# A change to a kernel

A Trainium2 kernel in Tile for eight cores. Each change is traced through the code before it is run; then its result is given, and at the end why.

## The inputs

From the reference program:

~~~python
kernel_name = 'mk_prb_d1_jaxref_r8_bf7ebf'
~~~

The reference program's inputs, by name, type and shape, before any split over the cores:

~~~text
L0_attn_x: bfloat16 [2, 1024, 256]
L0_attn_norm_w: bfloat16 [256]
L0_attn_norm_b: bfloat16 [256]
L0_attn_x_proj_w: bfloat16 [256, 256]
L0_attn_dt_proj_w: bfloat16 [256, 128]
L0_attn_dt_proj_b: bfloat16 [256]
L0_attn_A_log: bfloat16 [256, 64]
L0_attn_D_param: bfloat16 [256]
L0_attn_out_proj_w: bfloat16 [256, 256]
L0_ffn_gate_w: bfloat16 [64, 256]
L0_ffn_gate_bias: bfloat16 [64]
L0_ffn_w_up_shared: bfloat16 [256, 512]
L0_ffn_w_down_shared: bfloat16 [512, 256]
L0_ffn_w1_experts: bfloat16 [64, 256, 128]
L0_ffn_w2_experts: bfloat16 [64, 128, 256]
~~~

## The kernel

This version passes the check below.

~~~python
import ml_dtypes
import numpy as np
import concourse.bass as bass
from concourse import mybir
dt = mybir.dt
ALU = mybir.AluOpType
AF = mybir.ActivationFunctionType
BF = dt.bfloat16
F32 = dt.float32
QUARTER = ("core_b", "hbm")
def input_shard_spec():
    return {
        "L0_attn_x": ("core_a", None, None),
        "L0_attn_dt_proj_w": (QUARTER, None),
        "L0_attn_dt_proj_b": (QUARTER,),
        "L0_attn_A_log": (QUARTER, None),
    }
def kernel(tc, ins, outs):
    with tc.manual_schedule():
        _body(tc, ins, outs)
def _body(tc, ins, outs):
    nc = tc.nc
    V, S, G, T, SY = nc.vector, nc.scalar, nc.gpsimd, nc.tensor, nc.sync
    ins = {n: t[tuple(slice(None) for _ in t.shape)] for n, t in ins.items()}
    out = outs[0][:, :, :]
    NJ, GJ = 32, 8
    J = [2 * i for i in range(8)] + [2 * i + 1 for i in range(8)] + [16 + 2 * i for i in range(8)]
    J += [16 + i for i in (1, 5, 9, 13, 3, 11, 7, 15)]
    CH = [(0, 2), (8, 2), (1, 2), (9, 2), (16, 2), (24, 2), (17, 4), (19, 4)]
    NH = 8
    DB = 6
    EPS = 1e-5
    scr_u = nc.dram_tensor("scr_u", [64, 1024], BF)[:, :]
    scr_w = nc.dram_tensor("scr_w", [64, 256], BF)[:, :]
    eye = nc.inline_tensor(np.eye(256).astype(ml_dtypes.bfloat16), name="eye256")[:, :]
    halves = nc.inline_tensor(np.kron(np.eye(2), np.ones((64, 1))).astype(np.float32), name="halves")[:, :]
    with tc.sbuf_pool(name="c", bufs=1) as P, tc.psum_pool(name="ps", bufs=1) as PS:
        def tl(name, shape, d=F32, **kw):
            return P.tile(shape, d, name=name, **kw)
        def bank(shape, d=F32, tag="hp"):
            return PS.tile(shape, d, name=tag, bufs=2 if tag == "hp" else 1)
        def two_banks():
            return PS.tile([128, 1024], F32, name="dtp", bufs=2)
        xs = tl("xs", [128, 10, 256], BF)
        x_in = ins["L0_attn_x"]
        def load_x(t0, t1):
            SY.dma_start(out=xs[:, t0:t1, :], in_=x_in[0, t0 * 128 : t1 * 128, :].rearrange("(t p) d -> p t d", p=128))
        load_x(0, 2)
        load_x(2, 4)
        xpw = tl("xpw", [128, 2, 256], BF)
        S.dma_start(out=xpw[:], in_=ins["L0_attn_x_proj_w"].rearrange("(a p) d -> p a d", p=128))
        S.preload_act_table_set("natural_log_exp_and_others")
        dtw = tl("dtw", [64, 128], BF)
        SY.dma_start(out=dtw[:], in_=ins["L0_attn_dt_proj_w"])
        vec = tl("vec", [128, 3, 2], BF)
        for i, nm in enumerate(("L0_attn_norm_w", "L0_attn_norm_b")):
            S.dma_start(out=vec[:, i, :], in_=ins[nm].rearrange("(p k) -> p k", k=2))
        alog = tl("alog", [64, 64], BF)
        S.dma_start(out=alog[:], in_=ins["L0_attn_A_log"])
        dtbr = tl("dtbr", [1, 64], BF)
        S.dma_start(out=dtbr[:], in_=ins["L0_attn_dt_proj_b"].unsqueeze(0))
        load_x(4, 8)
        pid = SY.partition_id()
        q = pid % 4
        seq = tl("seq", [128, 2, 64], BF)
        SY.dma_start(out=seq[:], in_=eye[:, bass.ds(q * 64, 64)].rearrange("(p k) m -> p k m", k=2))
        mine = tl("mine", [128, 1])
        SY.dma_start(out=mine[:], in_=halves[:, bass.ds(pid // 4, 1)])
        SY.dma_start(out=xs[:, 8:10, :],
                     in_=x_in[0, bass.ds(q * 256, 256), :].rearrange("(t p) d -> p t d", p=128))
        ones = tl("ones", [128, 128], BF)
        G.memset(ones[:], 1.0)
        ident = tl("ident", [128, 128], BF)
        G.affine_select(out=ident[:], in_=ones[:], pattern=[[-1, 128]], compare_op=ALU.is_equal,
                        fill=0.0, base=0, channel_multiplier=1)
        wps = PS.tile([128, 128], F32, name="hp", bufs=2)
        def dummies(n):
            for i in range(n):
                T.matmul(wps[:], lhsT=ones[:], rhs=ones[:], start=True, stop=True)
        dummies(30)
        lneps = tl("lneps", [128, 3])
        G.memset(lneps[:, 2:3], 1e-37)
        G.memset(lneps[:, 0:1], EPS * EPS)
        G.memset(lneps[:, 1:2], EPS)
        ident2 = tl("ident2", [128, 64], BF)
        G.tensor_add(out=ident2[:], in0=ident[:, 0:64], in1=ident[:, 64:128])
        sel = tl("sel", [128, 32, 2, 64], BF)
        for dh in range(2):
            G.tensor_copy(out=sel[:, :, dh, :],
                          in_=ident2[:, dh * 32 : dh * 32 + 32].unsqueeze(2).to_broadcast([128, 32, 64]))
        vecf = tl("vecf", [128, 3, 2])
        G.tensor_copy(out=vecf[:, 0:2], in_=vec[:, 0:2])
        alogd = tl("alogd", [64, 2, 64], BF)
        G.tensor_copy(out=alogd[:], in_=alog[:].unsqueeze(1).to_broadcast([64, 2, 64]))
        st = tl("st", [128, 10, 6])
        mv = tl("mv", [128, 10, 2])
        rr = tl("rr", [128, 8])
        r1 = tl("r1", [128, 2])
        Brep = tl("Brep", [128, 1024], BF)
        dth = tl("dth", [128, 2, 256], BF)
        uT = tl("uT", [128, 2, 256], BF)
        xhat = tl("ub", [128, 8, 256], BF, bufs=3)
        xnT = tl("wbc", [128, 2, 1024], BF, bufs=2)
        dtwT = tl("dtwT", [128, 64], BF)
        GT = tl("GT", [128, 2, 64], BF)
        xpB = tl("xpB", [128, 2, 2, 64], BF)
        xpC = tl("xpC", [128, 2, 2, 64], BF)
        Asc = tl("Asc", [128, 32])
        def bn(*ts):
            for t in ts:
                V.bn_stats(out=st[:, t, :], in_=xs[:, t, :])
        def aggr(*ts):
            for t in ts:
                V.bn_aggr(out=mv[:, t, :], in_=st[:, t, :])
        def rstd(t0, t1):
            rh = rr[:, t0:t1]
            S.activation(rh, mv[:, t0:t1, 1], AF.Ln, scale=1.0 + EPS, bias=lneps[:, 0:1])
            S.activation(rh, rh, AF.Exp, scale=-0.5)
        def normal(t, E=V):
            E.tensor_scalar(out=xhat[:, t, :], in0=xs[:, t, :], scalar1=mv[:, t, 0:1], scalar2=rr[:, t : t + 1],
                            op0=ALU.subtract, op1=ALU.mult)
        def xpose(h, c, k, ps):
            for t in range(2):
                T.transpose(ps[:, t * 128 : (t + 1) * 128], xhat[:, h * 4 + c * 2 + t, k::2], ident[:])
        def xn(on_act, h, c, k, ps):
            o = xnT[:, k, h * 512 + c * 256 : h * 512 + c * 256 + 256]
            if on_act:
                S.activation(o, ps, AF.Identity, scale=vecf[:, 0, k : k + 1], bias=vecf[:, 1, k : k + 1])
            else:
                V.tensor_scalar(out=o, in0=ps, scalar1=vecf[:, 0, k : k + 1], scalar2=vecf[:, 1, k : k + 1],
                                op0=ALU.mult, op1=ALU.add)
        def halves_mm(tag, w, h, row=None):
            ps = bank([128, 256], tag=tag)
            for hb in range(2):
                if row is not None:
                    T.matmul(ps[hb * 64 : hb * 64 + 64, :], lhsT=row, rhs=ones[0:1, :].unsqueeze(1).to_broadcast([1, 2, 128]),
                             start=True, stop=False)
            for hb in range(2):
                c0 = h * 512 + hb * 256
                for k in range(2):
                    T.matmul(ps[hb * 64 : hb * 64 + 64, :], lhsT=w[:, k, :], rhs=xnT[:, k, c0 : c0 + 256],
                             start=k == 0 and row is None, stop=k == 1)
            return ps
        zcs = {}
        def sp_abs(h, zps):
            zc = zcs[h] = tl("zc", [128, 256], F32, bufs=2)
            S.activation(zc[:], zps[:], AF.Abs)
        def sp_act(h):
            zc = zcs[h]
            S.activation(zc[:], zc[:], AF.Exp, scale=-1.0)
            S.activation(zc[:], zc[:], AF.Ln, bias=1.0)
        def sp_max(h, zps):
            V.scalar_tensor_tensor(out=dth[:, h, :], in0=zps[:], scalar=0.0, in1=zcs[h][:], op0=ALU.max, op1=ALU.add)
        def make_u(h, xqp):
            V.tensor_mul(out=uT[:, h, :], in0=xqp[:], in1=dth[:, h, :])
            for hb in range(2):
                store_u(h, hb, SY)
        def store_u(h, hb, E):
            c0 = h * 512 + hb * 256
            E.dma_start(out=scr_u[:, c0 : c0 + 256], in_=uT[hb * 64 : hb * 64 + 64, h, :])
        def b_mm(h):
            bps = bank([128, 512])
            for k in range(2):
                T.matmul(bps[:], lhsT=xpB[:, k].rearrange("p a b -> p (a b)"), rhs=xnT[:, k, h * 512 : h * 512 + 512],
                         start=k == 0, stop=k == 1)
            return bps
        def b_act(h, bps):
            S.activation(Brep[:, h * 512 : h * 512 + 512], bps[:], AF.Copy)
        ubs = {}
        def new_u(c):
            ubs[c] = tl("ub", [128, 4, 1024], BF, bufs=3)
        def load_u(c, sl=slice(0, 1024), i0=0, i1=4, dhs=(0, 1)):
            n, d0 = sl.stop - sl.start, CH[c][0] + i0 * CH[c][1]
            for dh in dhs:
                SY.dma_start(out=ubs[c][dh * 64 : dh * 64 + 64, i0:i1, sl],
                             in_=scr_u[dh * 32 + d0 : dh * 32 + CH[c][0] + (i1 - 1) * CH[c][1] + 1 : CH[c][1], sl]
                             .unsqueeze(0).to_broadcast([64, i1 - i0, n]))
        def load_tile_u(t, sl):
            for dh in range(2):
                SY.dma_start(out=u_of(t)[dh * 64 : dh * 64 + 64, sl],
                             in_=scr_u[dh * 32 + J[t], sl].unsqueeze(0).to_broadcast([64, sl.stop - sl.start]))
        def u_of(t):
            return ubs[t // 4][:, (J[t] - CH[t // 4][0]) // CH[t // 4][1]]
        def spread(ps, src, j, h):
            n = 512 if h is None else 256
            for hb in range(2):
                rhs = src[hb * 64 : hb * 64 + 64].rearrange("p h t -> p (h t)") if h is None else src[hb * 64 : hb * 64 + 64, h, :]
                T.matmul(ps[:, hb * 512 : hb * 512 + n],
                         lhsT=sel[hb * 64 : hb * 64 + 64, J[j]].rearrange("p a b -> p (a b)"),
                         rhs=rhs, start=True, stop=True)
        dAs, dbs, pu = {}, {}, {}
        def half_front(j, h, on_pe):
            ps = two_banks()
            spread(ps, dth, j, h)
            if on_pe:
                pu[j, h] = two_banks()
                spread(pu[j, h], uT, j, h)
            dA = dAs[j, h] = tl("dA", [128, 1024], F32, bufs=4)
            S.activation(dA[:, 0:512].rearrange("p (b t) -> p b t", b=2),
                         ps[:].rearrange("p (b t) -> p b t", b=2)[:, :, 0:256], AF.Exp, scale=Asc[:, J[j] : J[j] + 1])
        def half_db(j, h, on_dve=False):
            db = dbs[j, h] = tl("dbx", [128, 1024], BF, bufs=DB)
            sl = slice(h * 512, h * 512 + 512)
            if (j, h) in pu:
                V.tensor_mul(out=db[:, 0:512].rearrange("p (b t) -> p b t", b=2),
                             in0=pu[j, h][:].rearrange("p (b t) -> p b t", b=2)[:, :, 0:256],
                             in1=Brep[:, sl].rearrange("p (b t) -> p b t", b=2))
            else:
                (V if on_dve else G).tensor_mul(out=db[:, 0:512], in0=u_of(j)[:, sl], in1=Brep[:, sl])
        def half_scan(j, h, hg):
            V.tensor_tensor_scan(out=hg[:, j % GJ, h * 512 : h * 512 + 512], data0=dAs[j, h][:, 0:512],
                                 data1=dbs[j, h][:, 0:512], initial=hg[:, j % GJ, 511:512] if h else 0.0,
                                 op0=ALU.mult, op1=ALU.add)
        def front(j):
            ps = two_banks()
            spread(ps, dth, j, None)
            dA = dAs[j] = tl("dA", [128, 1024], F32, bufs=4)
            S.activation(dA[:].rearrange("p (h b t) -> p h b t", h=2, b=2),
                         ps[:].rearrange("p (b h t) -> p h b t", h=2, b=2), AF.Exp, scale=Asc[:, J[j] : J[j] + 1])
            db = dbs[j] = tl("dbx", [128, 1024], BF, bufs=DB)
            G.tensor_mul(out=db[:], in0=u_of(j), in1=Brep[:])
        def scan(j, hg):
            V.tensor_tensor_scan(out=hg[:, j % GJ, :], data0=dAs[j][:], data1=dbs[j][:], initial=0.0,
                                 op0=ALU.mult, op1=ALU.add)
        ps = bank([128, 64], BF, tag="yp")
        T.transpose(ps[:], dtw[:], ident[0:64, 0:64])
        dummies(9)
        bn(0, 1)
        aggr(0, 1)
        rstd(0, 2)
        S.activation(dtwT[:], ps[:], AF.Copy)
        gps = bank([128, 2, 64], tag="acc")
        for k in range(2):
            T.matmul(gps[:, k, :], lhsT=xpw[:, 0, k::2], rhs=dtwT[:], start=True, stop=True)
        pbc = bank([128, 2, 128], BF, tag="yp")
        for k in range(2):
            T.transpose(pbc[:, k, :], xpw[:, 1, k::2], ident[:])
        bn(2, 3)
        aggr(2, 3)
        normal(0)
        normal(1)
        rstd(2, 4)
        normal(2)
        normal(3)
        S.activation(GT[:], gps[:], AF.Copy)
        S.activation(xpB[:], pbc[:, :, 0:64].unsqueeze(2).to_broadcast([128, 2, 2, 64]), AF.Copy)
        xps = [[bank([128, 256], BF) for k in range(2)], [two_banks()[:].bitcast(BF)[:, 0:256] for k in range(2)]]
        for c in range(2):
            for k in range(2):
                xpose(0, c, k, xps[c][k])
        for c in range(2):
            for k in range(2):
                xn(k == 0, 0, c, k, xps[c][k][:, :])
        bn(4, 5, 6, 7)
        aggr(4, 5, 6, 7)
        S.activation(xpC[:], pbc[:, :, 64:128].unsqueeze(2).to_broadcast([128, 2, 2, 64]), AF.Copy)
        zps0 = halves_mm("acc", GT, 0, dtbr[:])
        aps = bank([128, 64])
        T.matmul(aps[:], lhsT=alogd[:].rearrange("p a b -> p (a b)"), rhs=ident[0:64, 0:64], start=True, stop=True)
        sp_abs(0, zps0)
        S.activation(Asc[0:64, :], aps[0:64, 0:32], AF.Exp)
        S.activation(Asc[64:128, :], aps[64:128, 32:64], AF.Exp)
        G.tensor_scalar_mul(out=Asc[:], in0=Asc[:], scalar1=-1.0)
        sp_act(0)
        rstd(4, 8)
        xqp0 = halves_mm("yp", seq, 0)
        bps0 = b_mm(0)
        b_act(0, bps0)
        sp_max(0, zps0)
        w1s, w2s, wbs = {}, {}, {}
        ROOTED = (5,)
        def load_wbc(c, parts=1):
            w = wbs[c] = tl("wbc", [128, 16, 256], BF, bufs=2)
            n = 16 // parts
            es = [e for e in range(0, 16, n) if c * 4 + e // 4 + 1 not in ROOTED or n > 4]
            for e in es:
                SY.dma_start(out=w[:, e : e + n],
                             in_=scr_w[c * 16 + e : c * 16 + e + n, :].unsqueeze(0).to_broadcast([128, n, 256]))
        def load_w1(c, e0=0, e1=8):
            if e0 == 0:
                w1s[c] = tl("w1", [128, 8, 256], BF, bufs=4)
            SY.dma_start(out=w1s[c][:, e0:e1],
                         in_=ins["L0_ffn_w1_experts"][c * 8 + e0 : c * 8 + e1].rearrange("e (p k) i -> p e (k i)", k=2))
        def load_w2(c, e0=0, e1=8):
            if e0 == 0:
                w2s[c] = tl("w2", [128, 8, 256], BF, bufs=4)
            SY.dma_start(out=w2s[c][:, e0:e1],
                         in_=ins["L0_ffn_w2_experts"][c * 8 + e0 : c * 8 + e1].rearrange("e p d -> p e d"))
        def load_experts(c):
            load_w1(c)
            load_w2(c)
        gw = tl("gw", [64, 256], BF)
        SY.dma_start(out=gw[:], in_=ins["L0_ffn_gate_w"])
        gb = tl("gb", [128, 64], BF)
        SY.dma_start(out=gb[:], in_=ins["L0_ffn_gate_bias"].unsqueeze(0).to_broadcast([128, 64]))
        wo = tl("wo", [128, 2, 256], BF)
        SY.dma_start(out=wo[:], in_=ins["L0_attn_out_proj_w"].rearrange("(a p) d -> p a d", p=128))
        SY.dma_start(out=vec[:, 2, :], in_=ins["L0_attn_D_param"].rearrange("(p k) -> p k", k=2))
        load_w1(0)
        make_u(0, xqp0)
        wup = tl("wup", [128, 2, 512], BF)
        wdn = tl("wdn", [128, 4, 256], BF)
        mvo = tl("mvo", [128, 2, 2])
        SY.dma_start(out=mvo[:], in_=mv[:, bass.ds(q * 2, 2), :])
        for c in range(2):
            new_u(c)
        nmr = tl("nmr", [128, 2])
        identf = tl("identf", [128, 128], F32)
        G.tensor_copy(out=identf[:], in_=ident[:])
        Wc = tl("Wc", [128, 4, 512], BF)
        G.memset(Wc[:].bitcast(F32), 0.0)
        xn1T = tl("xn1T", [128, 2, 256], BF)
        xn1 = tl("xn1", [128, 2, 256], F32)
        xn1Tf = tl("xn1Tf", [128, 2, 256], F32)
        gwT = tl("gwT", [128, 2, 64], F32)
        sc = tl("scb", [128, 2, 64], F32, bufs=2)
        sb = tl("scb", [128, 2, 64], F32, bufs=2)
        rw = tl("rw", [128, 2, 64], BF)
        def router_s():
            S.activation(r1[:], mvo[:, :, 1], AF.Ln, bias=lneps[:, 1:2])
            S.activation(r1[:], r1[:], AF.Exp, scale=-0.5)
            G.tensor_mul(out=nmr[:], in0=mvo[:, :, 0], in1=r1[:])
            G.tensor_scalar_mul(out=nmr[:], in0=nmr[:], scalar1=-1.0)
        def router_a():
            for t in range(2):
                S.activation(xn1[:, t, :], xs[:, 8 + t, :], AF.Identity, scale=r1[:, t : t + 1], bias=nmr[:, t : t + 1])
        def router_b():
            ps = bank([128, 128], BF)
            for k in range(2):
                T.transpose(ps[:, k * 64 : (k + 1) * 64], gw[:, k::2], ident[0:64, 0:64])
            S.activation(gwT[:].rearrange("p a b -> p (a b)"), ps[:], AF.Copy)
            for k in range(2):
                ps = bank([128, 256])
                for t in range(2):
                    T.transpose(ps[:, t * 128 : (t + 1) * 128], xn1[:, t, k::2], identf[:])
                S.activation(xn1Tf[:, k, :], ps[:], AF.Copy)
            G.tensor_copy(out=xn1T[:], in_=xn1Tf[:])
        def router_l():
            lps = bank([128, 2, 64])
            for t in range(2):
                for k in range(2):
                    T.matmul(lps[:, t, :], lhsT=xn1Tf[:, k, t * 128 : (t + 1) * 128], rhs=gwT[:, k, :],
                             start=k == 0, stop=k == 1)
            S.activation(sc[:], lps[:], AF.Exp, scale=-1.0)
            S.activation(sc[:], sc[:], AF.Ln, bias=1.0)
            S.activation(sc[:], sc[:], AF.Exp, scale=-1.0)
        def router_c():
            m8 = tl("gwT", [128, 16, 8], F32)
            V.tensor_add(out=sb[:], in0=sc[:], in1=gb[:].unsqueeze(1).to_broadcast([128, 2, 64]))
            yield
            for t in range(2):
                for g in range(8):
                    V.max(out=m8[:, t * 8 + g, :], in_=sb[:, t, g * 8 : g * 8 + 8])
                yield
            gs = tl("gs", [128, 2, 8], F32)
            V.tensor_add(out=gs[:].rearrange("p a b -> p (a b)"), in0=m8[:, :, 0], in1=m8[:, :, 1])
            yield
            g8 = tl("g8", [128, 2, 8], F32)
            t8 = tl("t8", [128, 2, 8], F32)
            mk = tl("mk", [128, 2, 8], F32)
            ms = tl("identf", [128, 2, 64], F32)
            for t in range(2):
                V.max(out=g8[:, t, :], in_=gs[:, t, :])
            yield
            V.tensor_tensor(out=mk[:], in0=gs[:], in1=g8[:, :, 3:4].to_broadcast([128, 2, 8]), op=ALU.is_lt)
            yield
            V.scalar_tensor_tensor(out=ms[:].rearrange("p t (a b) -> p (t a) b", b=8),
                                   in0=mk[:].rearrange("p t a -> p (t a)").unsqueeze(2).to_broadcast([128, 16, 8]),
                                   scalar=-1e30, in1=sb[:].rearrange("p t (a b) -> p (t a) b", b=8),
                                   op0=ALU.mult, op1=ALU.add)
            yield
            for t in range(2):
                V.max(out=t8[:, t, :], in_=ms[:, t, :])
            yield
            sm = tl("ssum", [128, 2], F32)
            for t in range(2):
                V.scalar_tensor_tensor(out=ms[:, t, :], in0=ms[:, t, :], scalar=t8[:, t, 5:6], in1=sc[:, t, :],
                                       op0=ALU.is_ge, op1=ALU.mult, accum_out=sm[:, t : t + 1])
            yield
            V.tensor_scalar_add(out=sm[:], in0=sm[:], scalar1=1e-20)
            yield
            V.reciprocal(out=sm[:], in_=sm[:])
            yield
            V.scalar_tensor_tensor(out=rw[:], in0=ms[:], scalar=2.5, in1=sm[:].unsqueeze(2).to_broadcast([128, 2, 64]),
                                   op0=ALU.mult, op1=ALU.mult)
            yield
        def router_d(sqw):
            wps = bank([64, 256], BF)
            for t in range(2):
                T.transpose(wps[:, t * 128 : (t + 1) * 128], rw[:, t, :], ident[:])
            wT = tl("wT", [64, 256], BF)
            S.activation(wT[:], wps[:], AF.Copy)
            S.activation(sqw[:], rw[:], AF.Ln, bias=lneps[:, 2:3])
            S.activation(sqw[:], sqw[:], AF.Exp, scale=0.5)
            load_u(3, dhs=(0,))
            SY.dma_start(out=scr_w, in_=wT[:])
            load_u(3, dhs=(1,))
            load_wbc(0, 2)
            load_experts(3)
        def c_weights():
            cps = bank([128, 64])
            for k in range(2):
                T.matmul(cps[:], lhsT=xpC[:, k].rearrange("p a b -> p (a b)"), rhs=xnT[:, k, 0:64],
                         start=k == 0, stop=k == 1)
            for dh in range(2):
                p = slice(dh * 64, dh * 64 + 64)
                S.activation(Wc[p, :, dh * 16 : dh * 16 + 496 : 33], cps[p, :].rearrange("p (a s) -> p a s", a=4), AF.Copy)
        hg = tl("hg", [128, GJ, 1024], BF, bufs=2)
        def hscan(j, h):
            half_scan(j, h, hg)
        def xn_act(c):
            ps = bank([128, 2, 256], BF)
            for k in range(2):
                xpose(1, c, k, ps[:, k, :])
            for k in range(2):
                xn(True, 1, c, k, ps[:, k, :])
        half_front(0, 0, True)
        normal(4)
        normal(5)
        normal(6, G)
        normal(7, G)
        half_db(0, 0)
        hscan(0, 0)
        xn_act(0)
        half_front(1, 0, True)
        half_db(1, 0)
        xn_act(1)
        hscan(1, 0)
        router_s()
        load_w2(0, 0, 4)
        load_tile_u(3, slice(0, 512))
        load_u(1, slice(0, 512), 0, 2)
        load_u(1, slice(0, 512), 2, 4)
        load_w2(0, 4, 8)
        zps1 = halves_mm("acc", GT, 1, dtbr[:])
        sp_abs(1, zps1)
        sp_act(1)
        half_front(2, 0, True)
        half_db(2, 0)
        xqp1 = halves_mm("yp", seq, 1)
        bps1 = b_mm(1)
        sp_max(1, zps1)
        make_u(1, xqp1)
        b_act(1, bps1)
        hscan(2, 0)
        load_w1(1)
        load_u(0, slice(512, 1024), 1)
        load_u(1, slice(512, 1024))
        SY.dma_start(out=wup[:], in_=ins["L0_ffn_w_up_shared"].rearrange("(p k) i -> p k i", k=2))
        SY.dma_start(out=wdn[:], in_=ins["L0_ffn_w_down_shared"].rearrange("(b p) d -> p b d", p=128))
        new_u(2)
        load_u(2)
        load_w2(1)
        load_experts(2)
        half_front(3, 0, False)
        half_db(3, 0)
        half_front(4, 0, False)
        half_db(4, 0)
        hscan(3, 0)
        router_a()
        half_front(5, 0, False)
        half_db(5, 0)
        hscan(4, 0)
        half_front(6, 0, False)
        half_db(6, 0)
        hscan(5, 0)
        half_front(7, 0, False)
        half_db(7, 0)
        half_front(0, 1, True)
        router_b()
        half_front(1, 1, False)
        half_db(1, 1)
        router_l()
        hscan(6, 0)
        half_db(0, 1)
        rc = router_c()
        hscan(7, 0)
        c_weights()
        zb = tl("wo", [128, 512], BF)
        ys = [tl(f"ys{g}", [128, 16, 128], BF) for g in range(2)]
        own = tl("xn1", [128, 4, 64, 2], BF)
        zall = tl("zall", [128, 8, 512], BF)
        WoTp = tl("xn1Tf", [128, 2, 2, 256], BF)
        WoTD = tl("xpw", [128, 2, 256], BF)
        state = {"first": True}
        def accumulate(lhsT, rhs, last):
            for t in range(2):
                T.matmul(acc[:, t, :], lhsT=lhsT(t), rhs=rhs, start=state["first"] and t == 0, stop=last,
                         skip_group_check=True)
            state["first"] = False
        def parts_of(c):
            return 4 if any(4 * c < f <= 4 * c + 4 for f in ROOTED) else 1
        ON_POOL = (2, 4, 7, 9, 11, 13)
        rs, ss, avs = {}, {}, {}
        later = []
        pairs = [64, 66] + list(range(0, 64, 2))
        NP, NQ = len(pairs), len(pairs) // 2
        def pair_up(p):
            e0 = pairs[p]
            f, t = p // 2, p % 2
            if t == 0:
                rs[f] = tl("r", [128, 4, 256], BF, bufs=2)
            if e0 < 64 and e0 % 8 == 6 and e0 // 8 + 4 < 8:
                later.append((load_w1, e0 // 8 + 4))
            if f in ROOTED:
                q0 = pairs[2 * f]
                hp = bank([128, 4, 128])
                for k in range(2):
                    T.matmul(hp[:], lhsT=xn1T[:, k, t * 128 : (t + 1) * 128],
                             rhs=w1s[q0 // 8][:, q0 % 8 : q0 % 8 + 4, k * 128 : (k + 1) * 128], start=k == 0, stop=k == 1)
                rt = rs[f][:].rearrange("p a b -> p (a b)").rearrange("p (t e i) -> p t e i", t=2, e=4)
                for e in range(4):
                    S.activation(rt[:, t, e, :], hp[:, e, :], AF.Relu, scale=sqw[:, t, q0 + e : q0 + e + 1])
                return
            hp = bank([128, 2, 256])
            for i in range(2):
                for k in range(2):
                    if e0 < 64:
                        lw = w1s[e0 // 8][:, e0 % 8 + i, k * 128 : (k + 1) * 128]
                    else:
                        lw = wup[:, k, (e0 - 64 + i) * 128 : (e0 - 63 + i) * 128]
                    T.matmul(hp[:, i, :], lhsT=lw, rhs=xn1T[:, k, :], start=k == 0, stop=k == 1)
            S.activation(rs[p // 2][:, p % 2 * 2 : p % 2 * 2 + 2, :], hp[:], AF.Relu)
        def quad_sq(f):
            s = ss[f] = tl("s", [128, 4, 256], BF, bufs=4)
            src = rs[f]
            if f in ROOTED:
                rt = src[:].rearrange("p a b -> p (a b)").rearrange("p (t e i) -> p t e i", t=2, e=4)
                src = bank([128, 4, 256], BF)
                for t in range(2):
                    for e in range(4):
                        T.transpose(src[:, e, t * 128 : (t + 1) * 128], rt[:, t, e, :], ident[:])
            S.activation(s[:], src[:], AF.Square)
        def quad_mul(f, on_pool):
            avs[f] = ss[f]
            e0 = pairs[2 * f]
            if e0 < 64:
                if f not in ROOTED:
                    a = avs[f] = tl("a", [128, 4, 256], BF, bufs=3)
                    (G if on_pool else V).tensor_mul(out=a[:], in0=ss[f][:], in1=wbs[e0 // 16][:, e0 % 16 : e0 % 16 + 4, :])
                if e0 % 16 == 12 and e0 // 16 + 2 < 4:
                    later.append((lambda c: load_wbc(c, parts_of(c)), e0 // 16 + 2))
        def pair_down(p):
            a, e0 = avs[p // 2], pairs[p]
            for i in range(2):
                rhs = w2s[e0 // 8][:, e0 % 8 + i, :] if e0 < 64 else wdn[:, e0 - 64 + i, :]
                accumulate(lambda t: a[:, p % 2 * 2 + i, t * 128 : (t + 1) * 128], rhs, False)
            if e0 < 64 and e0 % 8 == 6 and e0 // 8 + 4 < 8:
                later.append((load_w2, e0 // 8 + 4))
        def y_part(yp, hg, s0, s1):
            o = yp[:].rearrange("p (j k) -> p j k", k=16)
            for i in range(s0, s1):
                for a in range(4):
                    T.matmul(o[a * 32 : a * 32 + 32], lhsT=Wc[:, a, i * 32 : i * 32 + 32], rhs=hg[:, :, a * 16 + i :: 64],
                             start=i == 0, stop=i == 15, skip_group_check=True)
        wop = tl("uT", [128, 2, 2, 128], BF)
        def out_weights():
            G.tensor_copy(out=vecf[:, 2], in_=vec[:, 2])
            for k in range(2):
                ps = bank([128, 2, 128], BF)
                for a in range(2):
                    T.transpose(ps[:, a, :], wo[:, a, k::2], ident[:])
                S.activation(WoTD[:, k, :], ps[:].rearrange("p a b -> p (a b)"), AF.Copy, scale=vecf[:, 2, k : k + 1])
            for a in range(2):
                for dh in range(2):
                    G.tensor_copy(out=wop[:, a, dh, :].rearrange("p (g q j) -> p g q j", g=2, q=4),
                                  in_=wo[:, a, :].rearrange("p (q h g j) -> p h g q j", q=4, h=2, g=2)[:, dh])
        def turn_weights(g):
            for dh in range(2):
                ps = bank([128, 2, 128], BF)
                for a in range(2):
                    for b in range(2):
                        T.transpose(ps[b * 64 : b * 64 + 64, a, :], wop[:, a, dh, g * 64 : g * 64 + 64], ident[:])
                S.activation(WoTp[:, g, dh, :], ps[:].rearrange("p a b -> p (a b)"), AF.Copy,
                             scale=1.0 if g else mine[:, 0:1])
        sends = [(0, 8), (8, 16), (16, 24), (24, 31), (31, 32)]
        NS = len(sends)
        with tc.collective(replica_groups=[list(range(8))], shared_outs=[ys[0][:], ys[1][:], zall[:]], sems=NS + 1) as cc:
            incs = {}
            dests = [[(0, 0, 2, 8)], [(0, 1, 2, 8)], [(1, 0, 2, 8)], [(1, 1, 4, 4), (1, 3, 8, 2), (1, 7, 16, 1)],
                     [(1, 15, 16, 1)]]
            def send(i, tb):
                incs[i] = 0
                r0 = 0
                for g, p0, step, n in dests[i]:
                    incs[i] += cc.remote_dma_broadcast_einops(
                        ys[g][p0::step].rearrange("p k f -> p (k f)"), tb[r0 : r0 + n * 16, :],
                        remote_sem=cc.sems[i], repeat="R (j k) f -> S (R j) (k f)", sizes={"k": 16})
                    r0 += n * 16
            n_up = n_sq = n_mul = n_down = 0
            acc = None
            LA = 3
            def advance(want, last=False):
                nonlocal n_up, n_sq, n_mul, n_down
                while n_up < min(want, NP) or last and n_down < NP:
                    if n_up < NP:
                        pair_up(n_up)
                        n_up += 1
                    if n_sq < NQ and (n_up > 2 * n_sq + 2 or n_up == NP):
                        quad_sq(n_sq)
                        n_sq += 1
                    if n_mul < n_sq - (0 if n_sq == NQ else mul_lag):
                        quad_mul(n_mul, n_mul in ON_POOL)
                        n_mul += 1
                    for _ in range(2 if n_mul == NQ else 1):
                        if n_down < 2 * (n_mul - (0 if n_mul == NQ else 1)):
                            pair_down(n_down)
                            n_down += 1
            mul_lag, FLUSH = 2, 20
            PAIRED = (1, 3, 4, 5, 6, 7)
            for j in range(NH):
                if j + 2 < NH:
                    half_front(j + 2, 1, False)
                    half_db(j + 2, 1, j + 2 == NH - 1)
                else:
                    front(j + 2)
                if j == 2:
                    acc = PS.tile([128, 2, 256], F32, name="acc", bufs=1)
                if j in PAIRED:
                    advance(n_up + 1)
                if j == 4:
                    assert next(rc, None) is None
                    new_u(3)
                    sqw = tl("gwT", [128, 2, 64], F32)
                    router_d(sqw)
                hscan(j, 1)
                if j == 0:
                    out_weights()
                if j == 2:
                    turn_weights(0)
                for _ in range((0, 4, 5, 4)[j] if j < 4 else 0):
                    next(rc, None)
            new_u(4)
            load_u(4)
            load_wbc(1, parts_of(1))
            front(NH + 2)
            n_front = NH + 3
            yq = []
            waiting, turning, turned = [], [], {}
            yq.append([hg, 0, 0, None])
            def y_work(n):
                if not yq:
                    return
                it = yq[0]
                hg_, i, r0, yp = it
                m = (sends[i][1] - sends[i][0]) * 16
                if r0 == 0:
                    yp = it[3] = PS.tile([128, m], F32, name="yp", bufs=1) if i < NS - 1 else bank([128, m])
                it[2] = r1 = min(16, r0 + n)
                y_part(yp, hg_, r0, r1)
                if r1 == 16:
                    yb = tl("zc", [128, m], BF, bufs=2)
                    if i == NS - 1:
                        V.tensor_copy(out=yb[:], in_=yp[:])
                    else:
                        S.activation(yb[:], yp[:], AF.Copy)
                    turning.append((i, m, yb))
                    yq.pop(0)
            def turn(i, m, yb):
                tb = tl("scb", [m, 128], BF, bufs=2)
                tp = bank([m, 128], BF)
                T.transpose(tp[:], yb[:], ident[:])
                o = tb[:].rearrange("p (a s d) -> p a d s", d=2, a=4)
                ti = tp[:].rearrange("p (a d s) -> p a d s", d=2, a=4)
                if i < NS - 1:
                    S.activation(o, ti, AF.Copy)
                else:
                    V.tensor_copy(out=o, in_=ti)
                waiting.append((i, tb))
                turned[i] = j
            def warm(n):
                wps = two_banks()
                for i in range(n):
                    T.matmul(wps[:, 0:512], lhsT=ident[:], rhs=hg[:, 0, 0:512], start=i == 0, stop=i == n - 1)
            for j in range(NH, NJ - 1):
                if j % GJ == 0:
                    hg = tl("hg", [128, GJ, 1024], BF, bufs=2)
                if j == NH + FLUSH + 1:
                    S.activation(zb[:], acc[:].rearrange("p a b -> p (a b)"), AF.Copy)
                ahead = min(NJ - 1, j + (3 if j < NH + 15 else 2))
                while n_front <= ahead:
                    front(n_front)
                    n_front += 1
                if j == NH + FLUSH + 1:
                    incz = cc.remote_dma_broadcast_einops(zall[:], zb[:], remote_sem=cc.sems[NS], repeat="R p c -> S p R c")
                if j % 4 == 2 and j // 4 + 3 < 8:
                    new_u(j // 4 + 3)
                    load_u(j // 4 + 3)
                scan(j, hg)
                for f, c in [later.pop(0) for _ in range(len(later))]:
                    f(c)
                while waiting and j >= turned[waiting[0][0]] + (1 if waiting[0][0] == 2 else 3):
                    send(*waiting.pop(0))
                advance(6 + -(-(j - NH + 1) * (NP - 6) // FLUSH), j == NH + FLUSH)
                if j == NH + 2:
                    for k in range(2):
                        accumulate(lambda t: xn1T[:, k, t * 128 : (t + 1) * 128], WoTD[:, k, :], False)
                    T.matmul(acc[:], lhsT=ident[:], rhs=xs[:, 8:10, :], start=False, stop=False, skip_group_check=True)
                if j == NH + 14:
                    for i in range(2):
                        cc.wait_inc(cc.sems[i], incs[i], acquire=[ys[0][:]])
                    SY.dma_start(out=own[:].rearrange("p k t d -> p (k t d)"),
                                 in_=ys[0][:].rearrange("p k f -> p (k f)")[:, bass.ds(q * 512, 512)])
                if j == NH + 18:
                    for dh in range(2):
                        accumulate(lambda t: own[:, 2 * t : 2 * t + 2].rearrange("p k t d -> p (k t) d")[:, :, dh], WoTp[:, 0, dh, :], False)
                while turning:
                    turn(*turning.pop(0))
                if j == NJ - 2:
                    turn_weights(1)
                    warm(4)
                y_work(8)
                if j % GJ == GJ - 1:
                    yq.append([hg, j // GJ, 0, None])
            yq.append([hg[:, 0 : GJ - 1, :], 3, 0, None])
            scan(NJ - 1, hg)
            y_work(16)
            warm(2)
            turn(*turning.pop(0))
            while waiting:
                send(*waiting.pop(0))
            yq.append([hg[:, GJ - 1 : GJ, :], 4, 0, None])
            y_work(16)
            warm(1)
            turn(*turning.pop(0))
            send(*waiting.pop(0))
            cc.wait_inc(cc.sems[NS], incz, acquire=[zall[:]])
            last = [two_banks() for b in range(2)]
            ops = [[PS.tile([128, 512], F32, name=n, bufs=2 if n == "hp" else 1)[:] for n in ns] for ns in (("acc", "hp"), ("yp", "hp"))]
            for c in (1, 3):
                ops.insert(c, [last[b][:, c // 2 * 512 : c // 2 * 512 + 512] for b in range(2)])
            for c in (1, 3, 0, 2):
                T.matmul(ops[c][0], lhsT=ident[:], rhs=zall[:, c, :], start=True, stop=False, skip_group_check=True)
            for i in range(2, NS):
                cc.wait_inc(cc.sems[i], incs[i], acquire=[ys[1][:]])
        def tail_mm(c, i):
            for dh in range(2):
                for b in range(2):
                    p, t0 = slice(b * 64, b * 64 + 64), (c * 2 + i) * 128
                    T.matmul(ops[c][b][:, i * 256 : i * 256 + 256],
                             lhsT=ys[1][p].rearrange("p k (t d) -> p (k t) d", d=2)[:, t0 : t0 + 128, dh],
                             rhs=WoTp[p, 1, dh, :], start=b == 1 and dh == 0, stop=dh == 1, skip_group_check=True)
        obs = {}
        def tail_out(n, c, i):
            if c not in obs:
                obs[c] = tl("s", [128, 2, 2, 256], BF, bufs=4)
            o = obs[c][:, :, i]
            sl = slice(i * 256, i * 256 + 256)
            S.activation(o[:, 0], ops[c][0][:, sl], AF.Copy)
            V.tensor_add(out=o[:, 1], in0=ops[c][1][:, sl], in1=zall[:, 4 + c, sl])
            if n < 6:
                tail_store(c, i, (SY, G, SY, SY, G, SY)[n])
        def tail_store(c, i, E):
            t0 = c * 256 + i * 128
            E.dma_start(out=out[:, t0 : t0 + 128, :].rearrange("b p d -> p b d"), in_=obs[c][:, :, i])
        units = ((1, 0), (0, 0), (2, 0), (1, 1), (0, 1), (2, 1), (3, 0), (3, 1))
        for n in range(3):
            tail_mm(*units[n])
        for n, (c, i) in enumerate(units):
            tail_out(n, c, i)
            if n + 3 < 8:
                tail_mm(*units[n + 3])
        for n in (6, 7):
            tail_store(*units[n], (S, SY)[n - 6])
~~~

## The check

Each version is built for the chip and then run in the instruction-level simulator with its race detector on. The run must end, and the outputs must be finite and agree with the reference within bounds. A version can fail by a data race, a semaphore race, a deadlock, NaN or inf, wrong values, a read of memory that it has not written, or a refusal by the build. The simulator fills memory that was never written with NaN and refuses most reads of bytes that still belong to an earlier tile. Tile gives a tile its slot at its first write; tiles of one tag take their slots in the order in which the code first writes them, while other ready work may be reordered; a deadlock over slots is found when the kernel is built.

## Change 1, to the kernel above

~~~diff
--- before.py
+++ after.py
@@ -547,11 +547,11 @@
                 accumulate(lambda t: a[:, p % 2 * 2 + i, t * 128 : (t + 1) * 128], rhs, False)
             if e0 < 64 and e0 % 8 == 6 and e0 // 8 + 4 < 8:
                 later.append((load_w2, e0 // 8 + 4))
-        def y_part(yp, hg, s0, s1):
-            o = yp[:].rearrange("p (j k) -> p j k", k=16)
+        def y_part(yp, hg, s0, s1, k0=0, nk=16):
+            o = yp[:].rearrange("p (j k) -> p j k", k=nk)
             for i in range(s0, s1):
                 for a in range(4):
-                    T.matmul(o[a * 32 : a * 32 + 32], lhsT=Wc[:, a, i * 32 : i * 32 + 32], rhs=hg[:, :, a * 16 + i :: 64],
+                    T.matmul(o[a * 32 : a * 32 + 32], lhsT=Wc[:, a, i * 32 : i * 32 + 32], rhs=hg[:, :, k0 * 64 + a * 16 + i : (k0 + nk) * 64 : 64],
                              start=i == 0, stop=i == 15, skip_group_check=True)
         wop = tl("uT", [128, 2, 2, 128], BF)
         def out_weights():
@@ -573,20 +573,23 @@
                         T.transpose(ps[b * 64 : b * 64 + 64, a, :], wop[:, a, dh, g * 64 : g * 64 + 64], ident[:])
                 S.activation(WoTp[:, g, dh, :], ps[:].rearrange("p a b -> p (a b)"), AF.Copy,
                              scale=1.0 if g else mine[:, 0:1])
-        sends = [(0, 8), (8, 16), (16, 24), (24, 31), (31, 32)]
+        sends = [(0, 8), (8, 16), (16, 24), (24, 31), (31, 32), (31, 32)]
         NS = len(sends)
         with tc.collective(replica_groups=[list(range(8))], shared_outs=[ys[0][:], ys[1][:], zall[:]], sems=NS + 1) as cc:
             incs = {}
             dests = [[(0, 0, 2, 8)], [(0, 1, 2, 8)], [(1, 0, 2, 8)], [(1, 1, 4, 4), (1, 3, 8, 2), (1, 7, 16, 1)],
-                     [(1, 15, 16, 1)]]
+                     [(1, 15, 16, 1)], [(1, 15, 16, 1)]]
+            def ks_of(i):
+                return (0, 16) if i < 4 else ((i - 4) * 8, 8)
             def send(i, tb):
                 incs[i] = 0
                 r0 = 0
                 for g, p0, step, n in dests[i]:
+                    k0, nk = ks_of(i)
                     incs[i] += cc.remote_dma_broadcast_einops(
-                        ys[g][p0::step].rearrange("p k f -> p (k f)"), tb[r0 : r0 + n * 16, :],
-                        remote_sem=cc.sems[i], repeat="R (j k) f -> S (R j) (k f)", sizes={"k": 16})
-                    r0 += n * 16
+                        ys[g][p0::step][:, k0 : k0 + nk].rearrange("p k f -> p (k f)"), tb[r0 : r0 + n * nk, :],
+                        remote_sem=cc.sems[i], repeat="R (j k) f -> S (R j) (k f)", sizes={"k": nk})
+                    r0 += n * nk
             n_up = n_sq = n_mul = n_down = 0
             acc = None
             LA = 3
@@ -643,11 +646,12 @@
                     return
                 it = yq[0]
                 hg_, i, r0, yp = it
-                m = (sends[i][1] - sends[i][0]) * 16
+                k0, nk = ks_of(i)
+                m = (sends[i][1] - sends[i][0]) * nk
                 if r0 == 0:
-                    yp = it[3] = PS.tile([128, m], F32, name="yp", bufs=1) if i < NS - 1 else bank([128, m])
+                    yp = it[3] = PS.tile([128, m], F32, name="yp", bufs=1) if i < 4 else bank([128, m])
                 it[2] = r1 = min(16, r0 + n)
-                y_part(yp, hg_, r0, r1)
+                y_part(yp, hg_, r0, r1, k0, nk)
                 if r1 == 16:
                     yb = tl("zc", [128, m], BF, bufs=2)
                     if i == NS - 1:
@@ -657,7 +661,7 @@
                     turning.append((i, m, yb))
                     yq.pop(0)
             def turn(i, m, yb):
-                tb = tl("scb", [m, 128], BF, bufs=2)
+                tb = tl("scb", [m, 128], BF, bufs=2) if i < 4 else tl(("identf", "gwT")[i - 4], [m, 128], BF)
                 tp = bank([m, 128], BF)
                 T.transpose(tp[:], yb[:], ident[:])
                 o = tb[:].rearrange("p (a s d) -> p a d s", d=2, a=4)
@@ -713,52 +717,65 @@
                 if j % GJ == GJ - 1:
                     yq.append([hg, j // GJ, 0, None])
             yq.append([hg[:, 0 : GJ - 1, :], 3, 0, None])
-            scan(NJ - 1, hg)
+            for h in range(2):
+                sl = slice(h * 512, h * 512 + 512)
+                V.tensor_tensor_scan(out=hg[:, GJ - 1, sl], data0=dAs[NJ - 1][:, sl], data1=dbs[NJ - 1][:, sl],
+                                     initial=hg[:, GJ - 1, 511:512] if h else 0.0, op0=ALU.mult, op1=ALU.add)
             y_work(16)
             warm(2)
             turn(*turning.pop(0))
             while waiting:
                 send(*waiting.pop(0))
-            yq.append([hg[:, GJ - 1 : GJ, :], 4, 0, None])
-            y_work(16)
-            warm(1)
-            turn(*turning.pop(0))
-            send(*waiting.pop(0))
+            for h in range(2):
+                yq.append([hg[:, GJ - 1 : GJ, :], 4 + h, 0, None])
+                y_work(16)
+                warm(1)
+                turn(*turning.pop(0))
+                send(*waiting.pop(0))
             cc.wait_inc(cc.sems[NS], incz, acquire=[zall[:]])
             last = [two_banks() for b in range(2)]
             ops = [[PS.tile([128, 512], F32, name=n, bufs=2 if n == "hp" else 1)[:] for n in ns] for ns in (("acc", "hp"), ("yp", "hp"))]
             for c in (1, 3):
                 ops.insert(c, [last[b][:, c // 2 * 512 : c // 2 * 512 + 512] for b in range(2)])
-            for c in (1, 3, 0, 2):
+            def tail_z(c):
                 T.matmul(ops[c][0], lhsT=ident[:], rhs=zall[:, c, :], start=True, stop=False, skip_group_check=True)
-            for i in range(2, NS):
-                cc.wait_inc(cc.sems[i], incs[i], acquire=[ys[1][:]])
-        def tail_mm(c, i):
-            for dh in range(2):
-                for b in range(2):
-                    p, t0 = slice(b * 64, b * 64 + 64), (c * 2 + i) * 128
-                    T.matmul(ops[c][b][:, i * 256 : i * 256 + 256],
-                             lhsT=ys[1][p].rearrange("p k (t d) -> p (k t) d", d=2)[:, t0 : t0 + 128, dh],
-                             rhs=WoTp[p, 1, dh, :], start=b == 1 and dh == 0, stop=dh == 1, skip_group_check=True)
-        obs = {}
-        def tail_out(n, c, i):
-            if c not in obs:
-                obs[c] = tl("s", [128, 2, 2, 256], BF, bufs=4)
-            o = obs[c][:, :, i]
-            sl = slice(i * 256, i * 256 + 256)
-            S.activation(o[:, 0], ops[c][0][:, sl], AF.Copy)
-            V.tensor_add(out=o[:, 1], in0=ops[c][1][:, sl], in1=zall[:, 4 + c, sl])
-            if n < 6:
-                tail_store(c, i, (SY, G, SY, SY, G, SY)[n])
-        def tail_store(c, i, E):
-            t0 = c * 256 + i * 128
-            E.dma_start(out=out[:, t0 : t0 + 128, :].rearrange("b p d -> p b d"), in_=obs[c][:, :, i])
-        units = ((1, 0), (0, 0), (2, 0), (1, 1), (0, 1), (2, 1), (3, 0), (3, 1))
-        for n in range(3):
-            tail_mm(*units[n])
-        for n, (c, i) in enumerate(units):
-            tail_out(n, c, i)
-            if n + 3 < 8:
-                tail_mm(*units[n + 3])
-        for n in (6, 7):
-            tail_store(*units[n], (S, SY)[n - 6])
+            def tail_mm(c, i):
+                for dh in range(2):
+                    for b in range(2):
+                        p, t0 = slice(b * 64, b * 64 + 64), (c * 2 + i) * 128
+                        T.matmul(ops[c][b][:, i * 256 : i * 256 + 256],
+                                 lhsT=ys[1][p].rearrange("p k (t d) -> p (k t) d", d=2)[:, t0 : t0 + 128, dh],
+                                 rhs=WoTp[p, 1, dh, :], start=b == 1 and dh == 0, stop=dh == 1, skip_group_check=True)
+            obs = {}
+            def tail_out(c, i):
+                if c not in obs:
+                    obs[c] = tl("s", [128, 2, 2, 256], BF, bufs=4)
+                o = obs[c][:, :, i]
+                sl = slice(i * 256, i * 256 + 256)
+                S.activation(o[:, 0], ops[c][0][:, sl], AF.Copy)
+                V.tensor_add(out=o[:, 1], in0=ops[c][1][:, sl], in1=zall[:, 4 + c, sl])
+            def store(c, i, E):
+                t0 = c * 256 + i * 128
+                E.dma_start(out=out[:, t0 : t0 + 128, :].rearrange("b p d -> p b d"), in_=obs[c][:, :, i])
+            for h in range(2):
+                c0, c1 = 2 * h, 2 * h + 1
+                for i in (2, 3, 4 + h):
+                    cc.wait_inc(cc.sems[i], incs[i], acquire=[ys[1][:, 8 * h : 8 * h + 8]])
+                tail_z(c0)
+                tail_z(c1)
+                tail_mm(c0, 0)
+                tail_mm(c1, 0)
+                tail_out(c0, 0)
+                store(c0, 0, SY)
+                tail_mm(c0, 1)
+                tail_out(c1, 0)
+                store(c1, 0, G)
+                tail_mm(c1, 1)
+                tail_out(c0, 1)
+                if h == 0:
+                    store(c0, 1, SY)
+                tail_out(c1, 1)
+                if h == 0:
+                    store(c1, 1, G)
+            store(2, 1, S)
+            store(3, 1, SY)
~~~

### Trace

1. The hunks, in order.
 - `y_part` gains `k0` and `nk`: it alters the `rhs` stride slice and the view of `yp`.
 - `sends` and `dests` gain a sixth entry, so `NS` becomes 6 and there are 7 semaphores.
 - `ks_of` and `send` address column blocks of `ys`.
 - `y_work` sets `m` by `nk`, and uses tag "hp" for i >= 4.
 - `turn` puts `tb` of i = 4, 5 on tags "identf" and "gwT".
 - The last scan is split into halves, and sends 4 and 5 run in a loop.
 - The tail moves inside `tc.collective`. Its waits go into a loop over `h`, with `acquire=[ys[1][:, 8 * h : 8 * h + 8]]`.

2. `y_part` for i = 4: k0 = 0, nk = 8, `hg` view [128, 1, 1024]. The slice starts at a*16+i, at most 63, and stops at 512 in steps of 64, so it has 8 elements. For i = 5 the start is 512 to 575 and the stop is 1024, again 8. `m` = 1*8 = 8, and `o` is [32, 1, 8] per row group. For i = 0 the stop is 16*64 = 1024, as before. Shapes agree.

3. The split scan: does `dAs[31]` hold the halves in order? `front` writes `dA` as "p (h b t)" with h outermost, so columns 0:512 are tokens 0 to 511. `u_of(j)` and `Brep` run in token order, so `dbs` agrees. The second half starts from `hg[:, GJ - 1, 511:512]`, the element just written on VectorE. The Trainium skill's VectorE page says the per-op drain does not make such a read safe, so a wait is needed. The tile's tracked write-read dependence supplies it. The carry is rounded to bf16, as `half_scan` already does in eight tiles. This closes.

4. `y_work` and `turn`, both trips. Trip h = 0: `yp` is an "hp" bank [128, 8]. `yb` is "zc" [128, 8], now written by ScalarE because 4 is not NS-1. `tp` is "hp" [8, 128]. Trip h = 1 repeats this with VectorE copies. The transpose takes [128, 8] to [8, 128]; its 128 two-byte elements are an even run. "hp" has two slots, and each tile's last read precedes the next first write in program order, so no cycle of slots forms.

5. Tag reuse. "identf" last held `ms`, read last in `router_c`, and that generator is exhausted by `assert next(rc, None) is None` at j = 4. "gwT" last held `sqw`, read in `pair_up` for f = 5, well before the end. Each is 512 bytes per partition, against 256 for `tb`. The two late sends use separate buffers, so neither write overtakes a DMA source.

6. `send` for i = 4: `ys[1][15::16]` has 8 partitions, and `[:, 0:8]` flattens to [8, 1024]. The source is `tb[0:8, :]`, with k = 8, j = 1, R = 8, so (R j) = 8 and (k f) = 1024. i = 5 writes columns 8:16. The destinations are disjoint. How the broadcast splits eight rows is not printed.

7. Which tokens does each tail half read? `tail_mm(c, i)` takes t0 = (c*2+i)*128 over 64 tokens per k. c = 0, 1 covers tokens 0 to 511, k = 0 to 7. c = 2, 3 covers k = 8 to 15. So h = 0 needs sends 2, 3 and 4, and h = 1 needs 2, 3 and 5, exactly the waits written. No data is read ahead of its arrival.

8. PSUM in the tail. `ops[0]` is (acc, hp), `ops[1]` the low banks of the two "dtp" tiles, `ops[2]` (yp, hp) and `ops[3]` the high banks: eight distinct banks. `tail_z` starts the b = 0 bank over all 512 columns, and later matmuls add to set bits. In the b = 1 bank, the start for i = 1 clears bits after the i = 0 columns are finished; the PSUM page says only bits are cleared, not data. ScalarE or VectorE reads against `tail_mm(c, 1)` are same-bank pairs within a tile, which the tracker orders.

9. Output: `obs[c]` has four "s" tiles in four slots. Stores cover (0,0), (1,0), (0,1), (1,1), (2,0), (3,0), then (2,1), (3,1), all eight units, each after its `tail_out`. Could a remote peer starve? Every core issues all its sends before its tail waits, so the order of the sends gives no cross-core cycle.

10. The semaphores. Before, `for i in range(2, NS)` waited once on each of `cc.sems[2]` to `[4]`; sems 0, 1 and `NS` were also waited once. Now `for i in (2, 3, 4 + h)` runs twice: trip h = 0 waits on 2, 3, 4, and trip h = 1 on 2, 3, 5. `cc.wait_inc(cc.sems[2], incs[2], ...)` is therefore issued twice, while `send(2, tb)` runs once and raises the semaphore by `incs[2]` in all. Is the second argument an absolute level or an increase since the last wait? Its name, and its operand `incs[i]` (the sum that the sends return), read as an increase. On that reading the first wait consumes `incs[2]` and the second asks for a total of 2*`incs[2]`, which no send supplies. On the other reading the second wait passes at once. The body of `wait_inc` is not printed, and the Trainium skill does not say. No earlier line of the kernel waits twice on one of these semaphores, so no line closes this.

11. Weighing. Layout, slots, banks and arrival coverage all close by lines. The one open place is the repeated wait on `cc.sems[2]` and `cc.sems[3]`. If waits are counted as increases, trip h = 1 never gets past its first wait on any core, and the run stops. If they are levels, the version should pass. The forecast leans slightly to a hang at that second wait, with a pass nearly as likely.

Verdict before the run: it deadlocks (chance of passing: 45 in 100).

### Result

The version deadlocked.

~~~text
concourse.bass_interp.DeadlockException: Deadlock detected!
 Core 3 deadlocked waiting for Sem111 (PE_88), sem=908 is_ge 913 in instruction I-1831
 Core 3 deadlocked waiting for Sem111 (PE_88), sem=908 is_ge 914 in instruction I-1832
 Core 
~~~

## Trying a fix

Step 10 found it: trip h = 1 announces `incs[2]` and `incs[3]` again, doubling totals that one send each supplies. Core 3's PE semaphore stays at 908, short of 913 and 914; likely `tail_mm(2, 0)` is what stands still. The message is cut after that.

~~~diff
--- before.py
+++ after.py
@@ -758,8 +758,9 @@
                 t0 = c * 256 + i * 128
                 E.dma_start(out=out[:, t0 : t0 + 128, :].rearrange("b p d -> p b d"), in_=obs[c][:, :, i])
+            for i in (2, 3):
+                cc.wait_inc(cc.sems[i], incs[i], acquire=[ys[1][:]])
             for h in range(2):
                 c0, c1 = 2 * h, 2 * h + 1
-                for i in (2, 3, 4 + h):
-                    cc.wait_inc(cc.sems[i], incs[i], acquire=[ys[1][:, 8 * h : 8 * h + 8]])
+                cc.wait_inc(cc.sems[4 + h], incs[4 + h], acquire=[ys[1][:, 8 * h : 8 * h + 8]])
                 tail_z(c0)
                 tail_z(c1)
~~~

Semaphores 2 and 3 are now announced once each, over all of `ys[1]`, so both halves wait for them; 4 and 5 are announced once over their own eight `k` columns. Every announced total is then supplied by one send. The remaining risks are how the whole and the half acquires overlap, and a race or a tolerance that the deadlock hid. Trace steps 7 and 8 hold for coverage and banks, so a pass is likely. Chance of passing: 84 in 100.

The patched version passed the check.

The run confirms that, with 2 and 3 announced once, the program ends with right outputs and no reported race; the patched version was not run on a chip. The patch cures the fault and gives up nothing: trip h = 0 needed sends 2 and 3 already, and the halves still wait apart for sends 4 and 5. That `tail_mm(2, 0)` is what stood still was a guess at left-out lines: the printed message names only the PE semaphore, and it is the patched run that ties the deadlock to the second announcements.

## Why change 1 failed

The rule that decides the case is the tools' settled behaviour of `cc.wait_inc`: by default it executes nothing and declares a further count, which this core's later accesses to the `acquire=` buffer wait for. Before the change, `for i in range(2, NS)` declared each of these semaphores once, over all of `ys[1]`, to match its one send. A chip would hang too, since no instruction supplies the missing counts (not run).

The trace in hindsight. Step 10 decided it: two declarations on `cc.sems[2]` against one send. The settled rule answers its open question: the argument is a gain, so the two declarations add up. Nothing is consumed by the first, though, as step 10 puts it.

Step 11 is false where it says "trip h = 1 never gets past its first wait": `wait_inc` holds no engine. The later reads of `ys[1][:, 8:16]` stall, while `tail_z(2)` and `tail_z(3)` do not depend on those counts. Steps 7 and 8 hold.

To carry over. When a change moves or repeats `cc.wait_inc` calls, set the total declared on each semaphore against what its sends supply, and check that the `acquire=` buffers still cover every later read or write that relied on the count.
